# A change to a kernel

A Trainium2 kernel in raw Bass. Each change is traced through the code before it is run; then its result is given, and at the end why.

## The inputs

From the reference program:

~~~python
kernel_name = 'mk_xattn_ffn_d1_seqx_r2_d386d2'
~~~

The reference program's inputs, by name, type and shape:

~~~text
x: float32 [1, 4096, 512]
ctx_2048: float32 [1, 3202, 1024]
mask_BxS2_if0: int32 [1, 3202]
L0_xattn_W_in: float32 [512, 512]
L0_xattn_b_in: float32 [512]
L0_xattn_g_res: float32 [512]
L0_xattn_g_init: float32 [1024]
L0_ffn_w1: float32 [512, 2048]
L0_ffn_b1: float32 [2048]
L0_ffn_w2: float32 [2048, 512]
L0_ffn_b2: float32 [512]
~~~

## The kernel

This version passes the check below. Parts that the changes do not touch are left out, as marked.

~~~python
import math
from contextlib import ExitStack
import concourse.bass as bass
from concourse import mybir
ALU = mybir.AluOpType
ACT = mybir.ActivationFunctionType
F32 = mybir.dt.float32
F32R = mybir.dt.float32r
BF16 = mybir.dt.bfloat16
I32 = mybir.dt.int32
U32 = mybir.dt.uint32
P = 128
S, D, HID = 4096, 512, 2048
CTX, DG = 3202, 1024
TI = 4
GR = P * TI
NG = S // GR
NT = S // P
K = D // P
M = HID // P
XR = 16
SR = 4
R = 4
# ... lines 24 to 27 left out
NA = 2
STEP = BLK - HIST
# ... lines 30 to 33 left out
MJ = 26
WCH = 8
WC = 2048
HB = 4
# ... lines 38 to 40 left out
A = -math.expm1(-0.001)
# ... lines 42 to 44 left out
def wait_apart(engine, sem, value):
    engine.wait_ge(sem, value)
    engine.nop(nofuse=True)
class Tally:
    def __init__(self, sem):
        self.sem, self.n, self.base = sem, 0, 0
    def inc(self, ins):
        ins.then_inc(self.sem, 1)
        self.n += 1
        return self.base + self.n
    def looped(self, i, first, per):
        self.entered, self.per = self.n, per
        self.base = (i - first) * per
# ... lines 58 to 61 left out
def xattn_ffn(nc, x, ctx, mask, w_in, b_in, g_res, g_init, w1, b1, w2, b2, out):
# ... lines 63 to 69 left out
    x1_dram = nc.dram_tensor("x1_part", [NG, P, TI, D], F32, kind="Internal").ap()
    table = nc.dram_tensor("scan_table", [NB * STEP, D], F32, kind="Internal").ap()
    es = ExitStack()
    with es:
        def sb(name, shape, dt=F32):
            return es.enter_context(nc.sbuf_tensor(name, shape, dt))
        def sem(name):
            return es.enter_context(nc.semaphore(name))
        HEAD = 2 * WCH * WC * 4
        KB = 1024
# ... lines 80 to 82 left out
        def place(name, shape, dt=F32, size=0, offset=None):
            where = at[0] if offset is None else offset
            t = nc.alloc_sbuf_tensor_at(name, shape, dt, offset=where)
            if offset is None:
                at[0] += size
            return t
        w_hi_at = at[0]
# ... lines 90 to 101 left out
        x_next = place("x_next", [P, TI, D], F32, 8 * KB)
        n_rows_at = at[0]
        n_rows = place("n_rows", [P, TI, D], F32, 8 * KB)
        g_f32 = place("g_f32", [P, D], F32, 2 * KB)
        h_hi = place("h_hi", [P, HB, GR], F32R, 8 * KB)
        h_lo = place("h_lo", [P, HB, GR], F32R, 8 * KB)
# ... lines 108 to 115 stand in the diff
        win_raw = place("win_raw", [P, K, D], F32, offset=w_hi_at + 4 * WC * 4)
        early_at = [x_next_at]
        def early(name, shape, dt=F32):
            t = place(name, shape, dt, offset=early_at[0])
            n = 2 if dt == BF16 else 4
            for v in shape[1:]:
                n *= v
            early_at[0] += -(-n // 32) * 32
            assert early_at[0] <= x_next_at + 8 * KB
            return t
# ... lines 126 to 131 stand in the diff
        b2_b = sb("b2_b", [P, D])
        g_init_b = sb("g_init_b", [P, D])
# ... lines 134 to 143 stand in the diff
        st_a = sb("st_a", [P, 2, 6])
        mv_a = sb("mv_a", [P, XR, 2])
        va_a = sb("va_a", [P, 2])
# ... lines 147 to 149 left out
        st_b = sb("st_b", [P, TI, 6])
        mv_b = sb("mv_b", [P, TI, 2])
        va_b = sb("va_b", [P, TI])
# ... lines 153 to 158 stand in the diff
        part_i = early("part_i", [P, 3, MJ], I32)
        part_f = early("part_f", [P, 3, MJ])
        cum_f = early("cum_f", [P, 3, MJ])
        one_row = early("one_row", [P, MJ])
        cum_i = early("cum_i", [P, 3, MJ], I32)
        ia = early("ia", [P, MJ], I32)
        ib = early("ib", [P, MJ], I32)
# ... lines 166 to 173 stand in the diff
        plug_f = early("plug_f", [P, NG, TI])
        plug = sb("plug", [P, NT], I32)
        idx = sb("idx", [P, TI], I32)
        def bank(name):
            return es.enter_context(nc.psum_tensor(name, [P, 512], F32))
# ... lines 179 to 185 stand in the diff
        small_loaded = sem("small_loaded")
        xa_loaded = [sem(f"xa_loaded{i}") for i in range(XR)]
        x1_stored = [sem(f"x1_stored{i}") for i in range(SR)]
        w1_loaded = [sem(f"w1_loaded{i}") for i in range(4)]
        w2_loaded = [sem(f"w2_loaded{i}") for i in range(4)]
# ... lines 191 to 196 stand in the diff
        gathered = [sem(f"gathered{i}") for i in range(TI)]
        out_stored = sem("out_stored")
        consts_made = sem("consts_made")
        mask_cleared = sem("mask_cleared")
        tot_ready = sem("tot_ready")
        tot_summed = sem("tot_summed")
        onehots = sem("onehots")
        counted = sem("counted")
# ... lines 205 to 211 stand in the diff
        mv_a_ready = sem("mv_a_ready")
        ra_ready = sem("ra_ready")
# ... lines 214 to 217 left out
        t_hi = sem("t_hi")
        t_lo = sem("t_lo")
        acc_done = sem("acc_done")
        h_used = sem("h_used")
        acc_read = sem("acc_read")
# ... lines 223 to 227 left out
        sq_done = sem("sq_done")
        rc_ready = sem("rc_ready")
        scaled = sem("scaled")
        l3_ready = sem("l3_ready")
        carried = sem("carried")
# ... lines 233 to 240 left out
        act_self = sem("act_self")
        dve_self = sem("dve_self")
        pool_self = sem("pool_self")
# ... lines 244 to 247 left out
        def _(sp):
# ... lines 249 to 257 left out
            def load_tile(t):
                sp.dma_start(xa(t), x_v[t // TI, :, t % TI, :]).then_inc(xa_loaded[t % XR], 16)
# ... lines 260 to 266 left out
            def block_rows(b):
                return ctx_v[bass.ds(block_start(b), BLK), :].rearrange("(p j) d -> p j d", j=R)
            def load_low_half(b):
                sp.dma_start(cl[:], block_rows(b)[:, :, 0:D]).then_inc(cl_loaded, 16)
            def load_high_half(b, j):
                wait_apart(sp, sq_done, R * b + j - 1)
                sp.dma_start(ch[:, j % 2, :], block_rows(b)[:, j, D:DG]).then_inc(ch_loaded[j % 2], 16)
            def store_block(b, src):
                wait_apart(sp, block_ready, b + 1)
                sp.dma_start(table[bass.ds(STEP * b, STEP), :].rearrange("(p j) d -> p j d", j=R),
                             src[HP:P, :, :]).then_inc(table_stored, 16)
            def load_w1(q):
                c = slice(q * D, (q + 1) * D)
                sp.dma_start(w_raw[:, 0:K, c], w1_v[:, :, c]).then_inc(w1_loaded[q], 16)
# ... lines 281 to 283 left out
            def store_x1(t):
                wait_apart(sp, acc_read, t + 1)
                sp.dma_start(x1_dram[t // TI, :, t % TI, :], xa(t)).then_inc(x1_stored[t % SR], 16)
# ... lines 287 to 330 stand in the diff
            load_w2(3)
# ... lines 332 to 344 stand in the diff
                    load_high_half(NA + g + 1, 0)
                    load_high_half(NA + g + 1, 1)
                    load_low_half(NA + g + 1)
                for i in range(TI):
                    wait_apart(sp, acc_read, NT + TI * g + i + 1)
                    sp.dma_start(out_v[g, :, i, :], x_cur[:, i, :]).then_inc(out_stored, 16)
# ... lines 351 to 359 left out
        def _(pool):
            own = Tally(pool_self)
            def step(ins):
                wait_apart(pool, pool_self, own.inc(ins))
# ... lines 364 to 380 left out
            def scales(t0, n):
                u = slice(t0 % XR, t0 % XR + n)
                wait_apart(pool, mv_a_ready, t0 + n)
                step(pool.tensor_scalar(va_a[:, 0:n], mv_a[:, u, 1], 1.0 + RMS_EPS, LN_EPS * RMS_EPS, ALU.mult, ALU.add))
                step(pool.tensor_tensor(ra[:, u], va_a[:, 0:n], neg_half[:, 0:n], ALU.pow))
                step(pool.tensor_tensor(mr_a[:, 0:n], mv_a[:, u, 0], ra[:, u], ALU.mult))
                pool.tensor_scalar(na_bias[:, u], mr_a[:, 0:n], -1.0, 1.0, ALU.mult, ALU.mult).then_inc(ra_ready, n)
            def low_w1(q, k, high_ready):
                pool.wait_ge(w_hi_done, high_ready)
                r = slice(q * D, (q + 1) * D)
                pool.tensor_tensor(w_lo[:, k, r], w_raw[:, k, r], w_hi[:, k, r].bitcast(F32),
                                   ALU.subtract).then_inc(w1_ready, 1)
            def low_w2(c, q, high_ready):
                pool.wait_ge(w_hi_done, high_ready)
# ... lines 395 to 403 stand in the diff
            def times_g_init(b, j, rows):
                pool.wait_ge(sq_done, R * b + j + 1)
                pool.tensor_tensor(rows[:, j, :], rows[:, j, :], g_init_b[:], ALU.mult).then_inc(g_scaled, 1)
            def gather_indices(g):
                step(pool.tensor_copy(idx[:], plug[:, bass.ds(TI * g, TI)]))
            def add_bias(i):
                step(pool.tensor_tensor(x_next[:, i, :], x_next[:, i, :], b_in_b[:], ALU.add))
            def add_context(g, i, blocks):
                rows = table[0:STEP * blocks, :]
                pool.indirect_dma_start(x_next[:, i, :], None, rows, bass.IndirectOffsetOnAxis(
                    ap=idx[:, i:i + 1].bitcast(U32), axis=0), compute_op=ALU.add).then_inc(gathered[i], 16)
            def group_scale(g):
# ... lines 416 to 424 stand in the diff
                band_part(q)
            pool.sem_inc(consts_made, 1)
            scales(4, 2)
# ... lines 428 to 465 stand in the diff
                for i in range(TI):
# ... lines 467 to 479 stand in the diff
                if prep:
                    gather_indices(g + 1)
                    pool.wait_ge(x_next_loaded, 16 * (g + 2))
# ... lines 483 to 501 left out
        def _(act):
            own = Tally(act_self)
# ... lines 504 to 516 left out
            def high_w2(c):
                act.wait_ge(w2_loaded[c], 16)
                act.activation(w_hi[:, 4 + c, :], w_raw[:, 4 + c, :], ACT.Copy).then_inc(w_hi_done, 1)
# ... lines 520 to 528 left out
                               scale=ra[:, u:u + 1]).then_inc(n_ready, 1)
            def tile_high(t):
# ... lines 531 to 541 stand in the diff
                for j in js:
                    act.wait_ge(g_scaled, R * b + j + 1)
                    act.activation(rows[:, j, :], rows[:, j, :], ACT.Copy, scale=rc[:, j:j + 1]).then_inc(scaled, 1)
            def transposed_high(g, i):
                act.wait_ge(t_done, NT + TI * g + i + 1)
                act.activation(xt_hi[:, :, i * P:(i + 1) * P], t_bank[i % 2][:].rearrange("p (k r) -> p k r", k=K),
                               ACT.Copy).then_inc(t_hi, 1)
            tile_norm(0)
            act.wait_ge(g_res_loaded, 16)
# ... lines 551 to 595 stand in the diff
                    transposed_high(0, 0)
# ... lines 597 to 601 left out
            def group(g, scan, prep):
                first = isinstance(g, int) and g == 0
                for m in range(M):
# ... lines 605 to 608 left out
                    act.wait_ge(h_used, NT + M * g + m - HB + 1)
# ... lines 610 to 626 stand in the diff
                            for j in range(SR):
                                act.wait_ge(x1_stored[j], 16 * NT // SR)
# ... lines 629 to 645 left out
        def _(pe):
            pe.wait_ge(consts_made, 4)
            for k in range(K):
                pe.wait_ge(win_loaded[k // 2], 16)
                for c in range(K):
                    ins = nc.tensor.transpose(acc[k][:, c * P:(c + 1) * P], win_raw[:, c, k * P:(k + 1) * P], ident[:])
# ... lines 652 to 663 stand in the diff
                nc.tensor.matmul(dst, a_hi, b_hi, start=first, stop=False)
                nc.tensor.matmul(dst, a_hi, b_lo, start=False, stop=False)
# ... lines 666 to 687 stand in the diff
                    ins = nc.tensor.matmul(h_bank[0][:, 0:NT], oh_p[:, j, :], oh_q[:, j, :], start=(j == 0), stop=(j == MJ - 1))
# ... lines 689 to 696 stand in the diff
                for k in range(K):
                    ins = nc.tensor.transpose(t_bank[i % 2][:, k * P:(k + 1) * P], n_rows[:, i, k * P:(k + 1) * P], ident[:])
# ... lines 699 to 718 stand in the diff
                if t == 31:
# ... lines 720 to 725 stand in the diff
                if m % 4 == 0:
# ... lines 727 to 730 left out
                if m == 0:
                    pe.wait_ge(t_hi, NT + TI * (g + 1))
                    pe.wait_ge(t_lo, NT + TI * (g + 1))
                for k in range(K):
                    c = slice(m * P, (m + 1) * P)
                    ins = split_product(h_bank[m % 2][:], w_hi[:, k, c], w_lo[:, k, c], xt_hi[:, k, :], xt_lo[:, k, :],
                                        k == 0, k == K - 1)
                ins.then_inc(ffn1_done, 1)
            def ffn2(g, m):
# ... lines 740 to 747 left out
                for i in range(TI):
                    s = slice(i * P, (i + 1) * P)
                    ins = split_product(acc[i][:], h_hi[:, m % HB, s], h_lo[:, m % HB, s], w_hi[:, c, r], w_lo[:, c, r],
                                        m == 0, m == M - 1)
                    if m == M - 1 and i < TI - 1:
                        ins.then_inc(acc_done, 1)
                ins.then_inc(h_used, 1)
            def group(g, scan, prep):
                for m in range(M):
                    if m == M - 1 and prep:
                        transpose_second(g + 1, 0)
                        transpose_second(g + 1, 1)
# ... lines 760 to 767 stand in the diff
                for m in range(M - LAG, M):
# ... lines 769 to 775 left out
        def _(dve):
            own = Tally(dve_self)
            def step(ins):
                dve.wait_ge(dve_self, own.inc(ins))
# ... lines 780 to 782 left out
            def tile_stats(t):
                dve.wait_ge(xa_loaded[t % XR], 16 * (t // XR) + 16)
                wait_apart(dve, dve_self, own.inc(dve.bn_stats(st_a[:, t % 2, :], xa(t))))
# ... lines 786 to 803 stand in the diff
                for j in js:
                    ins = dve.scalar_tensor_tensor(rows[:, j, :], carry, A ** (j + 1), rows[:, j, :], ALU.mult, ALU.add)
                if R - 1 in js:
                    ins.then_inc(block_ready, 1)
# ... lines 808 to 812 left out
            def mask_parts():
# ... lines 814 to 818 left out
                for v in range(3):
                    step(dve.tensor_tensor_scan(cum_f[:, v, :], one_row[:], part_f[:, v, :], 0.0, ALU.mult, ALU.add))
# ... lines 821 to 828 stand in the diff
                step(dve.tensor_tensor(ic[:], cum_f[:, 2, :], ia[:], ALU.add))
# ... lines 830 to 834 left out
            def mask_places():
                step(dve.tensor_copy(fa[:], ia[:]))
                step(dve.tensor_scalar(fa[:], fa[:], -1.0, None, ALU.add))
# ... lines 838 to 843 stand in the diff
                bits(ic[:], ia[:], TI - 1, ALU.bitwise_and)
                step(dve.tensor_tensor(ib[:], ib[:], ic[:], ALU.bitwise_or))
                step(dve.tensor_copy(pos_q[:], ib[:]))
# ... lines 847 to 866 stand in the diff
                for i in range(1, TI):
                    step(dve.tensor_tensor(cnt[:, :, i], cnt[:, :, i], cnt[:, :, i - 1], ALU.add))
# ... lines 869 to 878 stand in the diff
            def second_stats(g, i):
                dve.wait_ge(gathered[i], 16 * (g + 1))
                wait_apart(dve, dve_self, own.inc(dve.bn_stats(st_b[:, i, :], x_next[:, i, :])))
                dve.bn_aggr(mv_b[:, i, :], st_b[:, i, :]).then_inc(mv_b_ready, 1)
            def second_norm(g, i):
                dve.wait_ge(mv_b_ready, TI * (g + 1))
                dve.wait_ge(rb_ready, g + 1)
                if isinstance(g, int) and g == 0:
                    dve.wait_ge(t_done, NT - TI + i + 1)
                else:
                    dve.wait_ge(t_done, NT + TI * g)
                dve.tensor_scalar(n_rows[:, i, :], x_next[:, i, :], mv_b[:, i, 0:1], rb[:, i:i + 1],
                                  ALU.subtract, ALU.mult).then_inc(n_b_ready, 1)
            def transposed_low(g, i):
                dve.wait_ge(t_hi, NT + TI * g + i + 1)
                dve.tensor_tensor(xt_lo[:, :, i * P:(i + 1) * P], t_bank[i % 2][:].rearrange("p (k r) -> p k r", k=K),
# ... lines 895 to 902 stand in the diff
            tile_stats(4)
            tile_stats(5)
            for t in range(NT):
                if t > 0:
# ... lines 907 to 963 stand in the diff
                for m in range(M):
# ... lines 965 to 967 left out
                    dve.wait_ge(gelu_done, CREDIT + M * g + m + 1)
# ... lines 969 to 979 stand in the diff
                        for k in range(K):
                            r = slice(3 * D, 4 * D)
                            dve.tensor_tensor(w_lo[:, k, r], w_raw[:, k, r], w_hi[:, k, r].bitcast(F32),
                                              ALU.subtract).then_inc(w1_late, 1)
# ... lines 984 to 999 left out
                for i in range(TI):
                    if i < TI - 1:
                        dve.wait_ge(acc_done, (TI - 1) * g + i + 1)
                    else:
                        dve.wait_ge(h_used, NT + M * (g + 1))
# ... lines 1005 to 1011 stand in the diff
                own.looped(g, NB - NA, TI)
# ... lines 1013 to 1035 left out
~~~

## The check

Each version is built for the chip and then run in the instruction-level simulator with its race detector on. The run must end, and the outputs must be finite and agree with the reference within bounds. A version can fail by a data race, a semaphore race, a deadlock, NaN or inf, wrong values, a read of memory that it has not written, or a refusal by the build. The simulator fills memory that was never written with NaN and refuses most reads of bytes that still belong to an earlier tile. The race detector takes semaphore waits and drains, with what follows from them, as order. Queue order serves between TensorE's matmuls and transposes, except in the row-tile case below; on another engine it does not order a compute instruction's write after an earlier compute instruction's read, whatever the distance. It also counts as data races, when nothing orders them, two engines on one PSUM bank and 32-partition quadrant, reads included; two matmuls from different row tiles of one tiling mode into one bank and quadrant; and two Pool instructions in which different Q7 cores both read or both write the same 16 partitions, the cores being counted from each operand's start partition. A wait on an engine's compute instruction covers its earlier compute instructions. Most reads of SBUF or PSUM bytes last written under another tensor's name are refused, padding included.

## Change 1, to the kernel above

~~~diff
--- before.py
+++ after.py
@@ -108,8 +108,6 @@
         cl = place("cl", [P, R, D], F32, 8 * KB)
         ch_at = at[0]
         ch = place("ch", [P, 2, D], F32, 4 * KB)
-        l3_hi = place("l3_hi", [P, D], F32R, offset=ch_at)
-        l3_lo = place("l3_lo", [P, D], F32R, offset=ch_at + 2 * KB)
         xa_even = place("xa_even", [P, XR // 2, D], F32, offset=xt_at)
         xa_odd = place("xa_odd", [P, XR // 2, D], F32, offset=w_hi_at + 6 * WC * 4)
         oh_p = place("oh_p", [P, MJ, P], BF16, offset=w_hi_at + 5 * WC * 4)
@@ -126,6 +124,7 @@
         oh_q = early("oh_q", [P, MJ, NT], BF16)
         ch_all = place("ch_all", [P, R, D], F32, offset=x_cur_at)
         cl_next = place("cl_next", [P, R, D], F32, offset=w_lo_at + 5 * WC * 4)
+        ch_next = place("ch_next", [P, R, D], F32, offset=w_hi_at)
         def xa(t):
             return (xa_odd if t // 8 % 2 else xa_even)[:, t % 8, :]
         b_in_b = sb("b_in_b", [P, D])
@@ -134,10 +133,9 @@
         ident = sb("ident", [P, P])
         tri = early("tri", [P, P])
         ones = early("ones", [P, P])
-        band = early("band", [P, P])
-        band_hi = sb("band_hi", [P, P], F32R)
-        band_lo = sb("band_lo", [P, P], F32R)
+        band = sb("band", [P, P])
         iota_p = early("iota_p", [P, P])
+        iota_b = early("iota_b", [P, P], BF16)
         b1_c = sb("b1_c", [P, M])
         g_res_c = sb("g_res_c", [P, K])
         neg_half = sb("neg_half", [P, TI])
@@ -153,6 +151,8 @@
         rb = sb("rb", [P, TI])
         ss_h = sb("ss_h", [P, R])
         ss_l = sb("ss_l", [P, R])
+        ss_h_next = sb("ss_h_next", [P, R])
+        ss_l_next = sb("ss_l_next", [P, R])
         ss = sb("ss", [P, R])
         rc = sb("rc", [P, R])
         mask_i = early("mask_i", [P, MJ], I32)
@@ -166,8 +166,8 @@
         ic = early("ic", [P, MJ], I32)
         fa = early("fa", [P, MJ])
         fb = early("fb", [P, MJ])
-        pos_p = early("pos_p", [P, MJ])
-        pos_q = early("pos_q", [P, MJ])
+        pos_p = early("pos_p", [P, MJ], BF16)
+        pos_q = early("pos_q", [P, MJ], BF16)
         cnt = early("cnt", [P, NG, TI])
         row_tot = early("row_tot", [P, NG])
         grp = early("grp", [P, NG])
@@ -179,7 +179,8 @@
         t_bank = [bank(f"t_bank{i}") for i in range(2)]
         h_bank = [bank(f"h_bank{i}") for i in range(2)]
         acc = [bank(f"acc{i}") for i in range(TI)]
-        first_bank = [t_bank[0], t_bank[1], acc[2], acc[3]]
+        first_bank = [t_bank[0], t_bank[1], acc[2]]
+        p_bank = [acc[0], acc[1], h_bank[1]]
         mask_loaded = sem("mask_loaded")
         win_loaded = [sem(f"win_loaded{i}") for i in range(2)]
         g_res_loaded = sem("g_res_loaded")
@@ -191,6 +192,7 @@
         cl_loaded = sem("cl_loaded")
         cl_next_loaded = sem("cl_next_loaded")
         ch_all_loaded = sem("ch_all_loaded")
+        ch_next_loaded = sem("ch_next_loaded")
         ch_loaded = [sem(f"ch_loaded{i}") for i in range(2)]
         table_stored = sem("table_stored")
         x_next_loaded = sem("x_next_loaded")
@@ -205,7 +207,6 @@
         cnt_ready = sem("cnt_ready")
         cnt_summed = sem("cnt_summed")
         plug_ready = sem("plug_ready")
-        band_ready = sem("band_ready")
         win_t = sem("win_t")
         win_hi_done = sem("win_hi_done")
         win_lo_done = sem("win_lo_done")
@@ -287,44 +288,43 @@
             def wait_x1(t):
                 wait_apart(sp, x1_stored[t % SR], 16 * (t // SR + 1))
             sp.sem_inc(table_stored, STORED)
-            for t in range(1, 6):
+            for t in range(1, 8):
                 load_tile(t)
             wait_apart(sp, zeroed, 2)
             load_first_rows(ch_all, slice(D, DG), ch_all_loaded)
+            load_tile(8)
             load_first_rows(cl, slice(0, D), cl_loaded)
-            for t in range(6, XR):
-                load_tile(t)
+            load_tile(9)
+            sp.dma_start(ch_next[:], block_rows(1)[:, :, D:DG]).then_inc(ch_next_loaded, 16)
+            sp.dma_start(cl_next[:], block_rows(1)[:, :, 0:D]).then_inc(cl_next_loaded, 16)
             for t in range(NT):
                 if t > 0:
                     store_x1(t - 1)
-                if t >= 3:
-                    wait_x1(t - 3)
-                    if t - 3 + XR < NT:
-                        load_tile(t - 3 + XR)
-                if t == 4:
-                    sp.dma_start(cl_next[:], block_rows(1)[:, :, 0:D]).then_inc(cl_next_loaded, 16)
-                if t == 8:
-                    wait_apart(sp, sq_done, R)
-                    sp.dma_start(ch_all[:], block_rows(1)[:, :, D:DG]).then_inc(ch_all_loaded, 16)
-                if t == 15:
+                if t + 10 < NT:
+                    if t + 10 >= XR:
+                        wait_x1(t + 10 - XR)
+                    load_tile(t + 10)
+                if t == 16:
                     store_block(0, cl)
-                if t == 17:
+                if t == 18:
+                    wait_apart(sp, plug_ready, 1)
+                    for j in range(TI):
+                        wait_x1(j)
+                    sp.dma_start(x_next[:], x1_dram[0, :, :, :]).then_inc(x_next_loaded, 16)
+                if t == 20:
                     wait_apart(sp, table_stored, STORED + 16)
                     load_low_half(NA)
-                if t == 19:
-                    wait_apart(sp, plug_ready, 1)
-                    wait_apart(sp, band_ready, 1)
-                    sp.dma_start(x_next[:], x1_dram[0, :, :, :]).then_inc(x_next_loaded, 16)
+                if t == 21:
+                    store_block(1, cl_next)
                 if t == 22:
-                    store_block(1, cl_next)
                     load_high_half(NA, 0)
                     load_high_half(NA, 1)
-                if t == 25:
+                if t == 26:
                     wait_apart(sp, table_stored, STORED + 16 * 2)
                     load_w2(1)
-                if t == 27:
+                if t == 28:
                     load_w1(2)
-                if t == 29:
+                if t == 30:
                     load_w1(3)
             store_x1(NT - 1)
             load_w2(2)
@@ -332,13 +332,14 @@
             for t in range(NT - SR, NT):
                 wait_x1(t)
             def group(g, scan, more, prep):
+                if scan:
+                    b = NA + g
+                    load_high_half(b, 2)
+                    load_high_half(b, 3)
                 if prep:
                     wait_apart(sp, x_cur_ready, g + 1)
                     sp.dma_start(x_next[:], x1_dram[g + 1, :, :, :]).then_inc(x_next_loaded, 16)
                 if scan:
-                    b = NA + g
-                    load_high_half(b, 2)
-                    load_high_half(b, 3)
                     store_block(b, cl)
                 if more:
                     wait_apart(sp, table_stored, STORED + 16 * (NA + g + 1))
@@ -395,9 +396,9 @@
                 r = slice(q * D, (q + 1) * D)
                 pool.tensor_tensor(w_lo[:, 4 + c, r], w_raw[:, 4 + c, r], w_hi[:, 4 + c, r].bitcast(F32),
                                    ALU.subtract).then_inc(w2_ready, 1)
-            def context_scale(b):
+            def context_scale(b, sum_h, sum_l):
                 pool.wait_ge(sq_done, R * b + R)
-                step(pool.tensor_tensor(ss[:], ss_h[:], ss_l[:], ALU.add))
+                step(pool.tensor_tensor(ss[:], sum_h[:], sum_l[:], ALU.add))
                 step(pool.tensor_scalar(ss[:], ss[:], 1.0 / DG, RMS_EPS, ALU.mult, ALU.add))
                 step(pool.tensor_tensor(rc[:], ss[:], neg_half[:], ALU.pow))
                 pool.tensor_scalar(rc[:], rc[:], B_COEF, 1.0, ALU.mult, ALU.mult).then_inc(rc_ready, 1)
@@ -416,9 +417,9 @@
                 wait_apart(pool, mv_b_ready, TI * (g + 1))
                 step(pool.tensor_scalar(va_b[:], mv_b[:, :, 1], LN_EPS, 1.0, ALU.add, ALU.mult))
                 pool.tensor_tensor(rb[:], va_b[:], neg_half[:], ALU.pow).then_inc(rb_ready, 1)
-            scales(0, 1)
             pool.memset(cl[:], 0.0).then_inc(zeroed, 1)
             pool.memset(ch_all[:], 0.0).then_inc(zeroed, 1)
+            scales(0, 1)
             scales(1, 1)
             scales(2, 2)
             for q in range(HP):
@@ -428,38 +429,44 @@
             for t in range(NT):
                 if t % 2 == 0 and t + 6 < NT:
                     scales(t + 6, 2)
-                if t == 3:
+                if t == 5:
                     pool.wait_ge(small_loaded, 16 * 4)
-                if 3 <= t <= 6:
-                    times_g_init(0, t - 3, cl)
-                if t == 6:
-                    context_scale(0)
-                if t in (8, 9):
+                if 5 <= t <= 8:
+                    times_g_init(0, t - 5, cl)
+                if t == 8:
+                    context_scale(0, ss_h, ss_l)
+                if 9 <= t <= 12:
+                    times_g_init(1, t - 9, cl_next)
+                if t == 12:
+                    context_scale(1, ss_h_next, ss_l_next)
+                if t in (13, 14):
                     for k in (0, 1):
-                        low_w1(0, 2 * (t - 8) + k, 1)
-                if 10 <= t <= 13:
-                    times_g_init(1, t - 10, cl_next)
-                if t == 13:
-                    context_scale(1)
-                if t in (15, 16):
+                        low_w1(0, 2 * (t - 13) + k, 1)
+                if t in (16, 17):
                     for q in (0, 1):
-                        low_w2(0, 2 * (t - 15) + q, 2)
-                if t in (19, 20):
-                    for k in (0, 1):
-                        low_w1(1, 2 * (t - 19) + k, 3)
-                if t == 20:
+                        low_w2(0, 2 * (t - 16) + q, 2)
+                if t == 19:
                     pool.wait_ge(plug_ready, 1)
                     gather_indices(0)
                     pool.wait_ge(x_next_loaded, 16)
-                if t in (21, 22):
-                    add_bias(2 * (t - 21))
-                    add_bias(2 * (t - 21) + 1)
+                if t in (20, 21):
+                    add_bias(2 * (t - 20))
+                    add_bias(2 * (t - 20) + 1)
                 if t == 23:
                     wait_apart(pool, table_stored, STORED + 16 * 2)
                     for i in range(TI):
                         add_context(0, i, 2)
+                if t in (26, 27):
+                    for k in (0, 1):
+                        low_w1(1, 2 * (t - 26) + k, 3)
             group_scale(0)
+            for q in range(4):
+                low_w2(1, q, 4)
             def group(g, scan, prep):
+                if scan:
+                    for j in range(R):
+                        times_g_init(NA + g, j, cl)
+                    context_scale(NA + g, ss_h, ss_l)
                 pool.wait_ge(n_b_ready, TI * (g + 1))
                 if not isinstance(g, int) or g > 0:
                     pool.wait_ge(out_stored, 16 * TI * g)
@@ -467,13 +474,6 @@
                     ins = pool.tensor_tensor(x_cur[:, i, :], x_next[:, i, :], b2_b[:], ALU.add)
                 ins.then_inc(x_cur_ready, 1)
                 first = isinstance(g, int) and g == 0
-                if first:
-                    for q in range(4):
-                        low_w2(1, q, 4)
-                if scan:
-                    for j in range(R):
-                        times_g_init(NA + g, j, cl)
-                    context_scale(NA + g)
                 if first:
                     for k in range(K):
                         low_w1(2, k, 5)
@@ -531,11 +531,11 @@
                 act.wait_ge(t_done, t + 1)
                 if t >= HB:
                     act.wait_ge(h_used, t - HB + 1)
-                act.activation(h_hi[:, t % HB, :], first_bank[t % 4][:], ACT.Copy).then_inc(t_hi, 1)
-            def squares(b, j, high, rows):
-                v = own.inc(act.activation(high, high, ACT.Square, accum_out=ss_h[:, j:j + 1]))
+                act.activation(h_hi[:, t % HB, :], first_bank[t % 3][:], ACT.Copy).then_inc(t_hi, 1)
+            def squares(j, high, rows, sum_h, sum_l):
+                v = own.inc(act.activation(high, high, ACT.Square, accum_out=sum_h[:, j:j + 1]))
                 act.wait_ge(act_self, v)
-                act.activation(high, rows[:, j, :], ACT.Square, accum_out=ss_l[:, j:j + 1]).then_inc(sq_done, 1)
+                act.activation(high, rows[:, j, :], ACT.Square, accum_out=sum_l[:, j:j + 1]).then_inc(sq_done, 1)
             def scale_rows(b, rows, js):
                 if 0 in js:
                     act.wait_ge(rc_ready, b + 1)
@@ -551,45 +551,47 @@
             for k in range(K):
                 act.wait_ge(win_t, k + 1)
                 act.activation(win_hi[:, k, :], acc[k][:], ACT.Copy, scale=g_res_c[:, k:k + 1]).then_inc(win_hi_done, 1)
+            tile_high(0)
             tile_norm(1)
-            tile_high(0)
             for v, src in ((g_init_b, g_init[0:D]), (b_in_b, b_in), (b2_b, b2)):
                 act.dma_start(v[:], src.rearrange("(a n) -> a n", a=1).to_broadcast([P, D])).then_inc(small_loaded, 16)
             act.dma_start(b1_c[:], b1.rearrange("(m p) -> p m", p=P),
                           allow_slow_non_contiguous=True).then_inc(small_loaded, 16)
+            tile_high(1)
             tile_norm(2)
-            tile_high(1)
             for t in range(NT):
                 if t + 2 < NT:
                     tile_high(t + 2)
                 if t + 3 < NT:
                     tile_norm(t + 3)
-                if t == 1:
+                if t == 8:
                     load_w1(0)
-                if t == 6:
+                if t == 11:
                     load_w2(0)
-                if t == 11:
+                if t == 15:
                     load_w1(1)
-                if 3 <= t <= 6:
-                    if t == 3:
+                if 5 <= t <= 8:
+                    if t == 5:
                         act.wait_ge(ch_all_loaded, 32)
                         act.wait_ge(cl_loaded, 32)
-                    squares(0, t - 3, ch_all[:, t - 3, :], cl)
-                if t == 7:
+                    squares(t - 5, ch_all[:, t - 5, :], cl, ss_h, ss_l)
+                if 9 <= t <= 12:
+                    if t == 9:
+                        act.wait_ge(ch_next_loaded, 16)
+                        act.wait_ge(cl_next_loaded, 16)
+                    squares(t - 9, ch_next[:, t - 9, :], cl_next, ss_h_next, ss_l_next)
+                if t in (10, 11):
+                    scale_rows(0, cl, (2 * (t - 10), 2 * (t - 10) + 1))
+                if t == 13:
                     high_w1(0)
-                if t in (8, 9):
-                    scale_rows(0, cl, (2 * (t - 8), 2 * (t - 8) + 1))
-                if 10 <= t <= 13:
-                    if t == 10:
-                        act.wait_ge(ch_all_loaded, 48)
-                        act.wait_ge(cl_next_loaded, 16)
-                    squares(1, t - 10, ch_all[:, t - 10, :], cl_next)
-                if t == 14:
+                if t in (14, 15):
+                    scale_rows(1, cl_next, (2 * (t - 14), 2 * (t - 14) + 1))
+                if t == 16:
                     high_w2(0)
-                if t in (15, 16):
-                    scale_rows(1, cl_next, (2 * (t - 15), 2 * (t - 15) + 1))
-                if t == 18:
+                if t == 20:
                     high_w1(1)
+                if t == 29:
+                    high_w2(1)
                 if t == 30:
                     for j in range(SR):
                         act.wait_ge(x1_stored[j], 16 * 24 // SR)
@@ -610,17 +612,16 @@
                     act.activation(h_hi[:, m % HB, :], h_bank[m % 2][:], ACT.Gelu, bias=b1_c[:, m:m + 1])
                     act.wait_ge(h_split, ONE + M * g + m)
                     act.activation(g_f32[:], h_bank[m % 2][:], ACT.Gelu, bias=b1_c[:, m:m + 1]).then_inc(gelu_done, 1)
-                    if scan and 1 <= m < 1 + R:
-                        j, b = m - 1, NA + g
-                        act.wait_ge(ch_loaded[j % 2], 16 * (2 * g + j // 2 + 1))
-                        if j == 0:
-                            act.wait_ge(cl_loaded, 16 * (b + 1))
-                        squares(b, j, ch[:, j % 2, :], cl)
-                    if scan and m == 6:
+                    if scan and m <= 2:
+                        b = NA + g
+                        for j in ((0, 1), (2,), (3,))[m]:
+                            act.wait_ge(ch_loaded[j % 2], 16 * (2 * g + j // 2 + 1))
+                            if j == 0:
+                                act.wait_ge(cl_loaded, 16 * (b + 1))
+                            squares(j, ch[:, j % 2, :], cl, ss_h, ss_l)
+                    if scan and m == 4:
                         scale_rows(NA + g, cl, range(R))
                     if first:
-                        if m == 0:
-                            high_w2(1)
                         if m == 5:
                             high_w1(2)
                         if m == 7:
@@ -652,12 +653,12 @@
                 ins.then_inc(win_t, 1)
             def transpose_first(t):
                 pe.wait_ge(n_ready, t + 1)
-                if t >= 4:
-                    pe.wait_ge(t_lo, t - 3)
-                elif t >= 2:
+                if t >= 3:
+                    pe.wait_ge(t_lo, t - 2)
+                elif t == 2:
                     pe.wait_ge(win_lo_done, K)
                 for k in range(K):
-                    ins = nc.tensor.transpose(first_bank[t % 4][:, k * P:(k + 1) * P],
+                    ins = nc.tensor.transpose(first_bank[t % 3][:, k * P:(k + 1) * P],
                                               n_rows[:, t % TI, k * P:(k + 1) * P], ident[:])
                 ins.then_inc(t_done, 1)
             def split_product(dst, a_hi, a_lo, b_hi, b_lo, first, final):
@@ -666,22 +667,22 @@
                 return nc.tensor.matmul(dst, a_lo, b_hi, start=False, stop=final)
             def project(t):
                 pe.wait_ge(t_lo, t + 1)
-                if t >= 2:
-                    pe.wait_ge(acc_read, t - 1)
+                if t >= 3:
+                    pe.wait_ge(acc_read, t - 2)
                 for k in range(K):
                     c = slice(k * P, (k + 1) * P)
                     if t == 0:
                         pe.wait_ge(win_hi_done, k + 1)
                         pe.wait_ge(win_lo_done, k + 1)
-                    ins = split_product(acc[t % 2][:], h_hi[:, t % HB, c], h_lo[:, t % HB, c],
+                    ins = split_product(p_bank[t % 3][:], h_hi[:, t % HB, c], h_lo[:, t % HB, c],
                                         win_hi[:, k, :], win_lo[:, k, :], k == 0, k == K - 1)
                 ins.then_inc(h_used, 1)
-            def carry(b, dst):
+            def carry(b, rows, dst):
                 pe.wait_ge(l3_ready, b + 1)
-                split_product(dst, band_hi[:], band_lo[:], l3_hi[:], l3_lo[:], True, True).then_inc(carried, 1)
+                nc.tensor.matmul(dst, band[:], rows[:, R - 1, :], start=True, stop=True).then_inc(carried, 1)
             def mask_totals():
                 pe.wait_ge(tot_ready, 1)
-                nc.tensor.matmul(h_bank[1][:, 0:3], tri[:], part_f[:, :, 0], start=True, stop=True).then_inc(tot_summed, 1)
+                nc.tensor.matmul(h_bank[0][:, 64:67], tri[:], part_f[:, :, 0], start=True, stop=True).then_inc(tot_summed, 1)
             def count_positions():
                 pe.wait_ge(onehots, 3)
                 for j in range(MJ):
@@ -689,8 +690,8 @@
                 ins.then_inc(counted, 1)
             def count_before():
                 pe.wait_ge(cnt_ready, 1)
-                nc.tensor.matmul(h_bank[1][:, 0:NG], tri[:], row_tot[:], start=True, stop=True)
-                nc.tensor.matmul(h_bank[1][:, 64:64 + NG], ones[:], row_tot[:], start=True, stop=True).then_inc(cnt_summed, 1)
+                nc.tensor.matmul(h_bank[0][:, 64:64 + NG], tri[:], row_tot[:], start=True, stop=True)
+                nc.tensor.matmul(h_bank[0][:, 96:96 + NG], ones[:], row_tot[:], start=True, stop=True).then_inc(cnt_summed, 1)
             def transpose_second(g, i):
                 pe.wait_ge(n_b_ready, TI * g + i + 1)
                 pe.wait_ge(t_lo, NT + TI * g + i - 1)
@@ -699,20 +700,22 @@
                 ins.then_inc(t_done, 1)
             transpose_first(0)
             transpose_first(1)
-            for t in range(NT):
+            project(0)
+            transpose_first(2)
+            for t in range(1, NT):
                 if t + 2 < NT:
                     transpose_first(t + 2)
-                if t == 1:
+                if t == 3:
                     mask_totals()
-                if t == 8:
+                if t == 12:
                     count_positions()
-                if t == 10:
+                if t == 14:
+                    pe.wait_ge(consts_made, 5)
+                    carry(0, cl, acc[3][:])
+                if t == 15:
                     count_before()
-                if t == 12:
-                    pe.wait_ge(band_ready, 1)
-                    carry(0, h_bank[0][:])
-                if t == 19:
-                    carry(1, h_bank[0][:])
+                if t == 18:
+                    carry(1, cl_next, acc[3][:])
                 if t == 30:
                     transpose_second(0, 0)
                     transpose_second(0, 1)
@@ -720,6 +723,7 @@
                     transpose_second(0, 2)
                     transpose_second(0, 3)
                 project(t)
+            pe.wait_ge(acc_read, NT - 2)
             pe.wait_ge(block_ready, NA)
             def ffn1(g, m):
                 pe.wait_ge(gelu_done, M * g + m + 1)
@@ -760,8 +764,8 @@
                     ffn1(g, m)
                     if m >= LAG:
                         ffn2(g, m - LAG)
-                    if scan and m == 8:
-                        carry(NA + g, t_bank[0][:])
+                    if scan and m == 6:
+                        carry(NA + g, cl, t_bank[0][:])
                 if prep:
                     transpose_second(g + 1, 2)
                     transpose_second(g + 1, 3)
@@ -786,18 +790,19 @@
                 dve.bn_aggr(mv_a[:, t % XR, :], st_a[:, t % 2, :]).then_inc(mv_a_ready, 1)
             def tile_low(t):
                 dve.wait_ge(t_hi, t + 1)
-                dve.tensor_tensor(h_lo[:, t % HB, :], first_bank[t % 4][:], h_hi[:, t % HB, :].bitcast(F32),
+                dve.tensor_tensor(h_lo[:, t % HB, :], first_bank[t % 3][:], h_hi[:, t % HB, :].bitcast(F32),
                                   ALU.subtract).then_inc(t_lo, 1)
             def tile_add(t):
                 dve.wait_ge(h_used, t + 1)
-                dve.tensor_tensor(xa(t), acc[t % 2][:], xa(t), ALU.add).then_inc(acc_read, 1)
+                dve.tensor_tensor(xa(t), p_bank[t % 3][:], xa(t), ALU.add).then_inc(acc_read, 1)
             def scan_row(b, rows, j):
                 if j == 1:
                     dve.wait_ge(scaled, R * b + R)
-                step(dve.scalar_tensor_tensor(rows[:, j, :], rows[:, j - 1, :], A, rows[:, j, :], ALU.mult, ALU.add))
-            def split_last(rows):
-                step(dve.tensor_copy(l3_hi[:], rows[:, R - 1, :]))
-                dve.tensor_tensor(l3_lo[:], rows[:, R - 1, :], l3_hi[:].bitcast(F32), ALU.subtract).then_inc(l3_ready, 1)
+                ins = dve.scalar_tensor_tensor(rows[:, j, :], rows[:, j - 1, :], A, rows[:, j, :], ALU.mult, ALU.add)
+                if j == R - 1:
+                    ins.then_inc(l3_ready, 1)
+                else:
+                    step(ins)
             def add_carry(b, carry, rows, js):
                 if 0 in js:
                     dve.wait_ge(carried, b + 1)
@@ -821,8 +826,9 @@
                 dve.tensor_copy(part_f[:, :, 0], cum_f[:, :, MJ - 1]).then_inc(tot_ready, 1)
             def mask_positions():
                 dve.wait_ge(tot_summed, 1)
-                step(dve.tensor_tensor(cum_f[:], cum_f[:], h_bank[1][:, 0:3].unsqueeze(2).to_broadcast([P, 3, MJ]), ALU.add))
+                step(dve.tensor_tensor(cum_f[:], cum_f[:], h_bank[0][:, 64:67].unsqueeze(2).to_broadcast([P, 3, MJ]), ALU.add))
                 step(dve.tensor_copy(cum_i[:], cum_f[:]))
+            def mask_carries():
                 bits(ia[:], cum_i[:, 0, :], 11, ALU.logical_shift_right)
                 step(dve.tensor_tensor(ib[:], cum_f[:, 1, :], ia[:], ALU.add))
                 bits(ia[:], ib[:], 11, ALU.logical_shift_right)
@@ -838,6 +844,8 @@
                 step(dve.tensor_scalar(fb[:], fa[:], 0.0, float(S), ALU.is_lt, ALU.mult))
                 step(dve.tensor_tensor(fa[:], fa[:], fb[:], ALU.add))
                 step(dve.tensor_scalar(ia[:], fa[:], -1.0, float(S), ALU.max, ALU.min))
+            def mask_rows():
+                step(dve.tensor_copy(iota_b[:], iota_p[:]))
                 bits(ib[:], ia[:], 2, ALU.arith_shift_right, P - 1, ALU.bitwise_and)
                 step(dve.tensor_copy(pos_p[:], ib[:]))
                 bits(ib[:], ia[:], 9, ALU.arith_shift_right, 2, ALU.logical_shift_left)
@@ -847,20 +855,16 @@
             def one_hots_p(j0, j1):
                 n = j1 - j0
                 dve.tensor_tensor(oh_p[:, j0:j1, :], pos_p[:, j0:j1].unsqueeze(2).to_broadcast([P, n, P]),
-                                  iota_p[:].unsqueeze(1).to_broadcast([P, n, P]), ALU.is_equal).then_inc(onehots, 1)
+                                  iota_b[:].unsqueeze(1).to_broadcast([P, n, P]), ALU.is_equal).then_inc(onehots, 1)
             def one_hots_q():
                 dve.tensor_tensor(oh_q[:], pos_q[:].unsqueeze(2).to_broadcast([P, MJ, NT]),
-                                  iota_p[:, 0:NT].unsqueeze(1).to_broadcast([P, MJ, NT]), ALU.is_equal).then_inc(onehots, 1)
-            def low_w_in():
+                                  iota_b[:, 0:NT].unsqueeze(1).to_broadcast([P, MJ, NT]), ALU.is_equal).then_inc(onehots, 1)
+            def low_w_in(ks):
                 dve.wait_ge(g_res_loaded, 16)
-                for k in range(K):
+                for k in ks:
                     dve.wait_ge(win_hi_done, k + 1)
                     dve.scalar_tensor_tensor(win_lo[:, k, :], acc[k][:], g_res_c[:, k:k + 1], win_hi[:, k, :].bitcast(F32),
                                              ALU.mult, ALU.subtract).then_inc(win_lo_done, 1)
-            def split_band():
-                dve.wait_ge(consts_made, 5)
-                step(dve.tensor_copy(band_hi[:], band[:]))
-                dve.tensor_tensor(band_lo[:], band[:], band_hi[:].bitcast(F32), ALU.subtract).then_inc(band_ready, 1)
             def count_rows():
                 dve.wait_ge(counted, 1)
                 step(dve.tensor_scalar(cnt[:].rearrange("p g i -> p (g i)"), h_bank[0][:, 0:NT], 1.0, None, ALU.min))
@@ -869,10 +873,10 @@
                 dve.tensor_copy(row_tot[:], cnt[:, :, TI - 1]).then_inc(cnt_ready, 1)
             def finish_plug():
                 dve.wait_ge(cnt_summed, 1)
-                step(dve.tensor_copy(grp[:], h_bank[1][:, 64:64 + NG]))
+                step(dve.tensor_copy(grp[:], h_bank[0][:, 96:96 + NG]))
                 step(dve.tensor_tensor_scan(fa[:, 0:NG], one_row[:, 0:NG], grp[:], -1.0, ALU.mult, ALU.add))
                 step(dve.tensor_tensor(fa[:, 0:NG], fa[:, 0:NG], grp[:], ALU.subtract))
-                step(dve.tensor_tensor(fa[:, 0:NG], fa[:, 0:NG], h_bank[1][:, 0:NG], ALU.add))
+                step(dve.tensor_tensor(fa[:, 0:NG], fa[:, 0:NG], h_bank[0][:, 64:64 + NG], ALU.add))
                 step(dve.tensor_tensor(plug_f[:], cnt[:], fa[:, 0:NG].unsqueeze(2).to_broadcast([P, NG, TI]), ALU.add))
                 dve.tensor_scalar(plug[:], plug_f[:].rearrange("p g i -> p (g i)"), 0.0, float(OFF), ALU.max, ALU.add).then_inc(plug_ready, 1)
             LOW = 2047
@@ -895,8 +899,9 @@
                                   xt_hi[:, :, i * P:(i + 1) * P].bitcast(F32), ALU.subtract).then_inc(t_lo, 1)
             tile_stats(0)
             tile_stats(1)
-            low_w_in()
+            low_w_in((0, 1))
             tile_low(0)
+            low_w_in((2, 3))
             tile_stats(2)
             tile_stats(3)
             tile_low(1)
@@ -907,57 +912,54 @@
                     tile_add(t - 1)
                 if t + 2 < NT:
                     tile_low(t + 2)
-                if t == 0:
+                if t == 1:
                     mask_parts()
+                if t == 4:
+                    mask_positions()
+                if t == 5:
+                    mask_carries()
+                if t == 6:
+                    mask_places()
+                if t == 7:
+                    mask_rows()
+                if t == 8:
+                    one_hots_q()
+                if t == 9:
+                    one_hots_p(0, MJ // 2)
+                if t == 10:
+                    one_hots_p(MJ // 2, MJ)
+                if t == 12:
+                    scan_row(0, cl, 1)
+                    scan_row(0, cl, 2)
+                if t == 13:
+                    scan_row(0, cl, 3)
+                    count_rows()
+                if t == 15:
+                    add_carry(0, acc[3][:], cl, range(R))
+                if t == 16:
+                    scan_row(1, cl_next, 1)
+                    scan_row(1, cl_next, 2)
+                    finish_plug()
+                if t == 17:
+                    scan_row(1, cl_next, 3)
+                if t == 19:
+                    add_carry(1, acc[3][:], cl_next, (0, 1))
+                if t == 20:
+                    add_carry(1, acc[3][:], cl_next, (2, 3))
                 if t + 6 < NT:
                     tile_stats(t + 6)
-                if t == 2:
-                    mask_positions()
-                if t == 3:
-                    mask_places()
-                    one_hots_q()
-                if t == 4:
-                    one_hots_p(0, MJ // 2)
-                if t == 5:
-                    one_hots_p(MJ // 2, MJ)
-                if t == 6:
-                    split_band()
-                if t == 9:
-                    count_rows()
-                if t == 11:
-                    scan_row(0, cl, 1)
-                    scan_row(0, cl, 2)
-                    scan_row(0, cl, 3)
-                    split_last(cl)
-                if t == 12:
-                    finish_plug()
-                if t == 13:
-                    add_carry(0, h_bank[0][:], cl, (0, 1))
-                if t == 14:
-                    add_carry(0, h_bank[0][:], cl, (2, 3))
-                if t == 17:
-                    scan_row(1, cl_next, 1)
-                    scan_row(1, cl_next, 2)
-                if t == 18:
-                    scan_row(1, cl_next, 3)
-                    split_last(cl_next)
-                if t == 20:
-                    add_carry(1, h_bank[0][:], cl_next, (0, 1))
-                if t == 21:
-                    add_carry(1, h_bank[0][:], cl_next, (2, 3))
-                if t in (26, 27):
-                    second_stats(0, 2 * (t - 26))
-                    second_stats(0, 2 * (t - 26) + 1)
                 if t == 28:
-                    second_norm(0, 0)
-                    second_norm(0, 1)
+                    for i in range(TI):
+                        second_stats(0, i)
                 if t == 29:
-                    second_norm(0, 2)
+                    for i in range(TI):
+                        second_norm(0, i)
                 if t == 30:
-                    second_norm(0, 3)
+                    transposed_low(0, 0)
+                    transposed_low(0, 1)
                 if t == 31:
-                    for i in range(TI):
-                        transposed_low(0, i)
+                    transposed_low(0, 2)
+                    transposed_low(0, 3)
             tile_add(NT - 1)
             def group(g, scan, prep):
                 first = isinstance(g, int) and g == 0
@@ -969,11 +971,10 @@
                     dve.wait_ge(h_used, NT + M * g + m - HB + 1)
                     dve.tensor_tensor(h_lo[:, m % HB, :], g_f32[:], h_hi[:, m % HB, :].bitcast(F32),
                                       ALU.subtract).then_inc(h_split, 1)
-                    if scan and m == 7:
+                    if scan and m == 5:
                         for j in range(1, R):
                             scan_row(NA + g, cl, j)
-                        split_last(cl)
-                    if scan and m == 9:
+                    if scan and m == 7:
                         add_carry(NA + g, t_bank[0][:], cl, range(R))
                     if first and m == 10:
                         dve.wait_ge(w_hi_done, 7)
@@ -1005,7 +1006,7 @@
                     dve.tensor_tensor(x_cur[:, i, :], acc[i][:], x_cur[:, i, :], ALU.add).then_inc(acc_read, 1)
             group(0, True, True)
             with dve.Fori(1, NB - NA) as g:
-                own.looped(g, 1, R + TI)
+                own.looped(g, 1, R - 2 + TI)
                 group(g, True, True)
             own.left(NB - NA - 1)
             with dve.Fori(NB - NA, NG - 1) as g:
~~~

### Trace

1. Diff by hunk.
 - `l3_hi`, `l3_lo`, `band_hi`, `band_lo`, `band_ready` go. `band` moves from the early area (under `x_next`) to its own tensor, and the carry becomes one F32 matmul.
 - New `ch_next` (8 KiB at `w_hi_at`), `ch_next_loaded`, `iota_b` (BF16), `ss_h_next`, `ss_l_next`; `pos_p`, `pos_q` become BF16.
 - `first_bank` has three banks; new `p_bank` is `acc[0]`, `acc[1]`, `h_bank[1]`. Mask matmuls move to `h_bank[0]` columns 64 and 96, carries to `acc[3]`.
 - SP: tiles load ten ahead, with `wait_x1(t + 10 - XR)` in place of `wait_x1(t - 3)`; stores and weight loads move.
 - Pool, ACT, PE, DVE: blocks move between trips; `own.looped` takes `R - 2 + TI`; group order changes.

2. Space and early area. Removing `band_hi` and `band_lo` frees 1024 B; `band` takes 512 B and the two sums 16 B each before padding. The early area loses `band` (512 B), gains `iota_b` (256 B) and shrinks `pos_p`, `pos_q`. Both shrink, so the assert and total hold.

3. `ch_next` against `w_hi`. Row j lies on `w_hi[:, 0, 512j:512j+512]`. Do the weights land on it while it is live? Last uses are `squares` on ACT at t 9 to 12. `high_w1(0)` at t = 13 overlaps row 0 only, assuming its hidden body writes the quarter that `low_w1` subtracts. The t = 10 call does `act.wait_ge(act_self, v)` on a later ACT instruction, which covers both t = 9 squares. `high_w1(1)` at t = 20 comes after `scale_rows(1, ...)` waited on `rc_ready` 2, which Pool raises after `sq_done` 8. Closed. Other residents of that chunk would stand in left-out lines.

4. Banks at the start. PE issues transposes 0 and 1 into `t_bank`, then `project(0)` into `acc[0]`. That bank held a win transpose read by ACT and DVE; `pe.wait_ge(win_hi_done, k + 1)` and `win_lo_done` at k = 0 cover both reads. Transpose 2 into `acc[2]` waits `win_lo_done` K. Transpose 3 reuses `t_bank[0]` after `t_lo` 1, and the ACT read is behind that through `t_hi`. `project(3)` reuses `acc[0]` after `acc_read` 1. Startup cycle? ACT does `tile_high(0)`, `tile_norm(1)`, `tile_high(1)`, `tile_norm(2)`; PE needs `n_ready` 2 before `project(0)` and 3 after it; DVE gives `t_lo` 1 between the two `low_w_in` halves, and neither half waits on PE's project. No cycle.

5. Mask in `h_bank[0]`. PE t = 3 writes 64:67 and DVE t = 4 reads. PE t = 12 writes 0:32 after `onehots` 3, which follows that read. PE t = 15 writes 64 and 96 after `cnt_ready`, which follows DVE's `cnt` read. DVE t = 16 waits `cnt_summed`. `project(2)` does not meet them, being in `h_bank[1]`. Values up to 127 and the one-hot results are exact in BF16; the -1 case in `pos_q` also is. Closed.

6. Carry. `scan_row` j = 3 raises `l3_ready`; PE t = 14 waits it, reads `rows[:, 3, :]`, writes `acc[3]`; `add_carry` waits `carried`. Both operands are F32, as for `tri`. Block 1's `l3_ready` (DVE t = 17) follows the t = 15 read of `acc[3]`, so the PE t = 18 write is ordered. `consts_made` 5 covers `band` through `pool.sem_inc` after `band_part`, whose body is left out. In the loop, steps per trip are two scan steps (j = 1, 2) plus four stats: R - 2 + TI = 6. Agrees.

7. Pool `rc`. `context_scale(1, ...)` at t = 12 writes `rc`, which ACT reads in `scale_rows(0, ...)` at t 10 and 11. It waits `sq_done` 8, raised at ACT t = 12, after those reads. Closed. The group reorder waits only on ACT m ≤ 2 before `x_cur`, and ACT's m = 0 squares satisfy the moved `load_high_half(b, 2)` and `(b, 3)`; no cycle.

8. `x_next` load at SP t = 18. Its early tenants end with `finish_plug`, so `plug_ready` 1 covers DVE and, through `counted` and `cnt_summed`, PE. `band` no longer lives there, so dropping `band_ready` is sound.

9. The x1 stores. Each store does `.then_inc(x1_stored[t % SR], 16)` with SR = 4, and `wait_x1(t)` waits `16 * (t // SR + 1)`. In the old loop trip t stored tile t-1, then waited for tile t-3. Tile t+1, the next user of that semaphore, was issued only at trip t+2. So one store per semaphore was in flight.

10. New loop by hand. Trips 1 to 5 store tiles 0 to 4; since `t + 10 >= XR` is false until t = 6, no x1 wait occurs. Trip 5 issues tile 4's store on `x1_stored[0]`, and tile 0's store from trip 1 is on the same semaphore, never waited. Trip 6 stores tile 5, then `wait_x1(0)`: `x1_stored[0] >= 16`. Two DMAs, 32 possible increments, are on that semaphore. Can tile 4's increments meet the wait for tile 0?

11. Does anything order tile 0's completion before tile 4's issue? The waits between are `store_x1`'s `acc_read`, which tracks DVE adds, none of them on `x1_stored`. The only other readers of `x1_stored` are ACT at t = 30, later ACT waits and SP t = 18. Queue order alone does not order the two stores' completions: the Trainium skill's DMA page says completion is not FIFO per issuing engine. It also says two DMAs in flight on one semaphore can let a wait pass early, so each in-flight slot needs its own semaphore. The suspicion stands.

12. Middle and last trips. At t = 14, `wait_x1(8)` asks `x1_stored[0] >= 48`; tile 12's store was issued at trip 13, before it. At t = 21, `wait_x1(15)` asks `x1_stored[3] >= 64` with tile 19 issued at trip 20. In general tile t-2 is issued one trip before tile t-6 is waited. What follows the wait is `load_tile(t + 10)`, which overwrites the slot that tile t-6's store reads: at t = 6, tile 16 into tile 0's slot.

13. Would another fault come first? Steps 3 to 8 show none before SP trip 6 in the printed lines. The wait could also be described as a data race on the `xa` slot, but it looks ambiguous whatever the timing, and it is met before the overwriting load is issued. It is in the program on every schedule. Forecast: a semaphore race on `x1_stored`, from a lookback of six tiles over four semaphores. The remaining doubt is whether the detector takes same-queue stores as ordered; the former one-in-flight pattern gives no evidence that it does.

Verdict before the run: it fails with a semaphore race (chance of passing: 8 in 100).

### Result

The version passed the check. It also gave the right result on a Trainium2 chip.

## Why change 1 passed

A near version failed with a data race:

~~~text
RaceCondition: Single-core race (core 0)
READ(ss_h) without proper synchronization with prior op WRITE(ss_h) which is Activation instruction #45, but this READ is only synchronized with Activation instructions through #43.
Prior Instruction I-1388 : ACT Activation wait:S[cl_next_loaded]>=16 out=[dt.float32@ch_next_71_set:[[2048, 128], [1, 512]], dt.float32@ss_h_set:[[4, 128], [1, 1]]] in=[dt.float32@ch_next_71_set:[[2048, 128], [1, 512]], 0, 1, 0] func=ActivationFunctionType.Square  update:S[act_self]++1
[cut]
~~~

From that version to this one (the hunks that bear on the fault; 2 others are left out):

~~~diff
--- before.py
+++ after.py
@@ -152,4 +152,6 @@
         ss_h = sb("ss_h", [P, R])
         ss_l = sb("ss_l", [P, R])
+        ss_h_next = sb("ss_h_next", [P, R])
+        ss_l_next = sb("ss_l_next", [P, R])
         ss = sb("ss", [P, R])
         rc = sb("rc", [P, R])
@@ -395,7 +397,7 @@
                 pool.tensor_tensor(w_lo[:, 4 + c, r], w_raw[:, 4 + c, r], w_hi[:, 4 + c, r].bitcast(F32),
                                    ALU.subtract).then_inc(w2_ready, 1)
-            def context_scale(b):
+            def context_scale(b, sum_h, sum_l):
                 pool.wait_ge(sq_done, R * b + R)
-                step(pool.tensor_tensor(ss[:], ss_h[:], ss_l[:], ALU.add))
+                step(pool.tensor_tensor(ss[:], sum_h[:], sum_l[:], ALU.add))
                 step(pool.tensor_scalar(ss[:], ss[:], 1.0 / DG, RMS_EPS, ALU.mult, ALU.add))
                 step(pool.tensor_tensor(rc[:], ss[:], neg_half[:], ALU.pow))
@@ -433,9 +435,9 @@
                     times_g_init(0, t - 5, cl)
                 if t == 8:
-                    context_scale(0)
+                    context_scale(0, ss_h, ss_l)
                 if 9 <= t <= 12:
                     times_g_init(1, t - 9, cl_next)
                 if t == 12:
-                    context_scale(1)
+                    context_scale(1, ss_h_next, ss_l_next)
                 if t in (13, 14):
                     for k in (0, 1):
@@ -531,8 +533,8 @@
                     act.wait_ge(h_used, t - HB + 1)
                 act.activation(h_hi[:, t % HB, :], first_bank[t % 3][:], ACT.Copy).then_inc(t_hi, 1)
-            def squares(b, j, high, rows):
-                v = own.inc(act.activation(high, high, ACT.Square, accum_out=ss_h[:, j:j + 1]))
+            def squares(j, high, rows, sum_h, sum_l):
+                v = own.inc(act.activation(high, high, ACT.Square, accum_out=sum_h[:, j:j + 1]))
                 act.wait_ge(act_self, v)
-                act.activation(high, rows[:, j, :], ACT.Square, accum_out=ss_l[:, j:j + 1]).then_inc(sq_done, 1)
+                act.activation(high, rows[:, j, :], ACT.Square, accum_out=sum_l[:, j:j + 1]).then_inc(sq_done, 1)
             def scale_rows(b, rows, js):
                 if 0 in js:
@@ -573,10 +575,10 @@
                         act.wait_ge(ch_all_loaded, 32)
                         act.wait_ge(cl_loaded, 32)
-                    squares(0, t - 5, ch_all[:, t - 5, :], cl)
+                    squares(t - 5, ch_all[:, t - 5, :], cl, ss_h, ss_l)
                 if 9 <= t <= 12:
                     if t == 9:
                         act.wait_ge(ch_next_loaded, 16)
                         act.wait_ge(cl_next_loaded, 16)
-                    squares(1, t - 9, ch_next[:, t - 9, :], cl_next)
+                    squares(t - 9, ch_next[:, t - 9, :], cl_next, ss_h_next, ss_l_next)
                 if t in (10, 11):
                     scale_rows(0, cl, (2 * (t - 10), 2 * (t - 10) + 1))
~~~

The riskiest place is the moved square sums of block 1. ACT now runs them at `9 <= t <= 12`, while Pool reads block 0's sums at `t == 8` in `context_scale(0, ss_h, ss_l)`, after `sq_done` reaches 4. Nothing makes ACT wait for that read before its `t == 9` square: `scale_rows(0, ...)`, with `act.wait_ge(rc_ready, b + 1)`, comes only at `t == 10`. Separate buffers keep it right: `squares(t - 9, ..., ss_h_next, ss_l_next)` with `context_scale(1, ss_h_next, ss_l_next)`.

The near version wrote the one `ss_h`. Its message names ACT #45, waiting on `cl_next_loaded` and squaring `ch_next` into `ss_h`: the first square at `t == 9`. The reader, synchronized only through #43, is likely Pool's `context_scale(0)`. The rule, from the message: a read must be ordered with every write of those bytes, and an engine's trip number orders nothing across engines.

The earlier kernel shared `ss_h` safely because `scale_rows(0, ...)` at `t == 8` waited for `rc_ready`, raised after Pool's read, before the `t == 10` squares. In the groups, `scale_rows` at `m == 4` does that for the next group.

The trace in hindsight. Step 13 went wrong. The count in steps 10 to 12 is right: at trip 6 `wait_x1(0)` runs with the stores of tiles 0 and 4 both on `x1_stored[0]`. But step 13 took the detector to reject this, while admitting doubt, and gave 8. Step 11's list of the other readers of `x1_stored` leaves out SP's `wait_x1(t)` loop after `store_x1(NT - 1)`; that loop runs later and changes nothing here. The passing version has the pattern and no report came, likely because the wait is already met by what SP knows: `acc_read` 6 follows DVE's wait for the load of tile 11, which SP issued right after tile 0's store on the same queue and engines; no message says so. The Trainium skill's DMA page warns that a wait can pass early with two DMAs in flight on one semaphore; it also says that an engine's increment lands only after every earlier write from that SDMA engine. Page and check therefore need not disagree here. One right result on the chip does not by itself prove the wait safe.

No step visited `ss_h`. Of what `context_scale(1, ...)` touches, step 7 tested `rc` only. Asking what stops ACT's `t == 9` square from overtaking Pool's `t == 8` read would have found that nothing does, since the `rc_ready` wait comes at `t == 10`, and that only the separate `ss_h_next` and `ss_l_next` make this harmless.

To carry over. When work is moved earlier in a multi-engine pipeline, look for a small buffer whose writer relied on an intervening wait now placed later, and check that it has its own copy.
